# A change to a kernel

A Trainium2 kernel in raw Bass. Each change is traced through the code before it is run; then its result is given, and at the end why.

## The inputs

From the reference program:

~~~python
kernel_name = 'mk_gnn_resnorm_d2_gnn_r8_73b5a0'
~~~

The reference program's inputs, by name, type and shape:

~~~text
x: float32 [12500, 128]
src: int32 [200000]
dst: int32 [200000]
L0_gnn_W_heads: float32 [8, 128, 64]
L0_gnn_a_heads: float32 [8, 128]
L0_gnn_gamma_h: float32 [8, 64]
L0_gnn_beta_h: float32 [8, 64]
L0_gnn_W_out: float32 [512, 128]
L0_gnn_a_out: float32 [256]
L0_gnn_gamma_o: float32 [128]
L0_gnn_beta_o: float32 [128]
L0_gnn_W_res: float32 [128, 128]
L0_gnn_b_res: float32 [128]
L1_gnn_Wl0: float32 [128, 128]
L1_gnn_Wr0: float32 [128, 128]
L1_gnn_b0: float32 [128]
L1_gnn_g0: float32 [128]
L1_gnn_be0: float32 [128]
L1_gnn_rm0: float32 [128]
L1_gnn_rv0: float32 [128]
L1_gnn_Wl1: float32 [128, 128]
L1_gnn_Wr1: float32 [128, 128]
L1_gnn_b1: float32 [128]
L1_gnn_g1: float32 [128]
L1_gnn_be1: float32 [128]
L1_gnn_rm1: float32 [128]
L1_gnn_rv1: float32 [128]
~~~

## The kernel

This version passes the check below. Parts that the changes do not touch are left out, as marked.

~~~python
from contextlib import ExitStack
import numpy as np
import concourse.bass as bass
from concourse import mybir
F32 = mybir.dt.float32
I32 = mybir.dt.int32
I16 = mybir.dt.int16
BF16 = mybir.dt.bfloat16
ALU = mybir.AluOpType
ACT = mybir.ActivationFunctionType
AX = mybir.AxisListType.X
ds = bass.ds
N = 12500
E = 200000
D = 128
H = 8
DH = 64
NP_ = 125
NT = N // NP_
TC = 4
CH = TC * NP_
NC = N // CH
EP = 125
ET = E // EP
TH = 8
# ... lines 26 to 28 left out
WIN = 22
NS = 5
SN = N // NS
NV = NS + 1
WHOLE = NS
SW = SN + WIN
NW = N + WIN
HP = H // 2
# ... lines 37 to 41 left out
SLOPE = 0.2
BN_EPS = 1e-5
LN_EPS = 1e-5
DEN_EPS = 1e-10
TINY = 1.2e-38
BIG = 1e30
class Links:
    def __init__(self, eng, sem, base=0):
        self.eng, self.sem, self.base, self.k = eng, sem, base, 0
    def __call__(self, ins):
        self.k += 1
        ins.then_inc(self.sem, 1)
        self.eng.wait_ge(self.sem, self.base + self.k)
def by_chunk(eng, *stages):
    with eng.Fori(0, NC // 2) as i:
        for stage in stages:
            for u in range(2):
                stage(i * 2, u)
    for stage in stages[:len(stages) * (NC % 2)]:
        stage(NC - 1, 0)
def gnn_kernel(nc, x, src_t, dst_t, dst, W_heads, a_heads, gamma_h, beta_h, W_out, a_out, gamma_o, beta_o,
               W_res, b_res, Wl0, Wr0, b0, g0, be0, rm0, rv0, Wl1, Wr1, b1, g1, be1, rm1, rv1, out):
    ctx = ExitStack()
    with ctx:
        def sb(name, shape, dt=F32):
            return ctx.enter_context(nc.sbuf_tensor(name, shape, dt))
        def psb(name, shape):
            return ctx.enter_context(nc.psum_tensor(name, shape, F32))
        def part(buf, p, at, *dims):
            n = int(np.prod(dims))
            names = "abc"[:len(dims)]
            v = buf[0:p, at:at + n]
            if len(dims) == 1:
                return v
            return v.rearrange(f"p ({' '.join(names)}) -> p {' '.join(names)}", **dict(zip(names, dims)))
        def sem(name):
            return ctx.enter_context(nc.semaphore(name))
        def dram(name, shape, dt=F32):
            return nc.dram_tensor(name, shape, dt).ap()
        t_gat0 = dram("t_gat0", (N, ROW0))
        t_gat1 = dram("t_gat1", (N, ROW1))
        t_sage0 = dram("t_sage0", (N, D))
# ... lines 84 to 97 stand in the diff
        basef = sb("basef", [EP, NV, NPAIR], I16)
        basei = acc[0:EP, 2048:2048 + NV * NPAIR].bitcast(I32)
# ... lines 100 to 115 left out
        smax = sb("smax", [EP, TH, H])
# ... lines 117 to 120 left out
        ident = sb("ident", [128, 128])
        identb = sb("identb", [128, 128], BF16)
# ... lines 123 to 129 stand in the diff
        wa = sb("wa", [128, 2 * H])
        prod = acc[:, 0:HP * D]
        woa = sb("woa", [128, HP, D + 2])
        wob = part(acc, 128, 16768, HP, D + 2)
# ... lines 134 to 142 left out
        brow = sb("brow", [1, D + 2])
        bres = sb("bres", [1, D])
        w_a = sb("w_a", [128, D])
        w_b = sb("w_b", [128, D])
        stg = sb("stg", [128, 2, CH])
        vrow = stg[:, :, :].rearrange("p u n -> p (u n)")[:, 0:5 * D].rearrange("p (i n) -> p i n", i=5)
# ... lines 149 to 157 stand in the diff
        nres = part(acc, NP_, 5120, NT, K0)
        nw3 = acc[0:NP_, 7168:7168 + NT * 3 * K0 // 2].bitcast(BF16).rearrange("p (t k) -> p t k", t=NT)
# ... lines 160 to 172 left out
        xt = part(acc, NP_, 12544, 2, TC, D)
        ht = part(acc, NP_, 12544 + 2 * TC * D, 2, TC, D)
        zt = part(acc, NP_, 12544 + 4 * TC * D, 2, TC, D)
        rowb = part(acc, NP_, 12544 + 4 * TC * D, 2, TC, ROW0)
# ... lines 177 to 189 stand in the diff
        cst = sem("cst")
        cst_l = sem("cst_l")
        alone = sem("alone")
        phase = sem("phase")
        sp_in = sem("sp_in")
# ... lines 195 to 203 left out
        mx_diag = sem("mx_diag")
        mx_bc = sem("mx_bc")
# ... lines 206 to 212 stand in the diff
        idx_in = [sem(f"idx_in{i}") for i in range(2)]
        rows_in = [sem(f"rows_in{i}") for i in range(2)]
# ... lines 215 to 228 left out
        fl_ps = sem("fl_ps")
        fl_sb = sem("fl_sb")
# ... lines 231 to 246 stand in the diff
        ENGINES = 5
        def phase_end(eng, k):
            eng.drain().then_inc(phase, 1)
            eng.wait_ge(phase, ENGINES * k)
        def node_ranges(eng, spec, run, after=None):
# ... lines 252 to 278 left out
        def value(eng, reg, most=MAX_HALVES):
# ... lines 280 to 309 left out
            def store(e, u):
                eng.wait_ge(S["row"], e + (u + 1 + primed))
                eng.dma_start(rows_of(table, e + u), src[:, u, :, 0:width]).then_inc(S[f"out{u}"], 16)
            def stored(e, u):
                eng.wait_ge(S[f"out{u}"], e * 8 + 16)
                eng.sem_inc(S["stored"], 1)
            by_chunk(eng, store, stored)
        @block.gpsimd
        def _(eng):
# ... lines 319 to 322 left out
            eng.memset(ones[:, :], 1.0).then_inc(cst, 1)
            eng.memset(zeros[:, :], 0.0).then_inc(cst, 1)
            link(eng.memset(ident[:, :], 0.0))
            link(eng.memset(sel[:, :, :], 0.0))
            eng.affine_select(out=ident[:, :], in_=ident[:, :], compare_op=ALU.not_equal, fill=1.0, base=0,
# ... lines 328 to 335 stand in the diff
                     allow_small_or_imprecise_dtypes=True).then_inc(cst, 1)
            eng.iota(pidx[:, 1:2], pattern=[[0, 1]], base=SB, channel_multiplier=-1,
                     allow_small_or_imprecise_dtypes=True).then_inc(cst, 1)
            eng.sem_inc(adx_ready, 2)
            eng.sem_inc(sums_ps, 2 * PAIRS)
            eng.sem_inc(sums_used, 2 * PAIRS)
            eng.sem_inc(rhs_ready, PAIRS)
# ... lines 343 to 349 stand in the diff
            pool_store(eng, n_x, 0, rowb, t_gat0, ROW0)
            phase_end(eng, 2)
# ... lines 352 to 371 left out
        def sp_pass(eng, spec, regs, bases):
# ... lines 373 to 377 left out
            def run(s0, v, lo, hi, w0):
# ... lines 379 to 402 left out
                for half in range(2):
# ... lines 404 to 411 stand in the diff
                    eng.dma_start(y1_d[p, :, ds(s * SN + ck * CH, CH)], stg[:, u, :]).then_inc(fl_out[u], 16)
                    for k in ([i - 1] if i else []) + ([i] if i == NCHUNK - 1 else []):
                        eng.wait_ge(fl_out[k % 2], s * (16 * NCHUNK // 2) + 16 * (k // 2 + 1))
                        eng.sem_inc(fl_free, 1)
            node_ranges(eng, spec, run, after)
        def sp_node(eng, S, first, second=None):
            def load(e, u):
                eng.wait_ge(S["stored"], e + (u + 1))
                eng.dma_start(xt[:, u, :, :], rows_of(first, e + u)).then_inc(S[f"in{u}"], 16)
                if second is not None:
                    eng.dma_start(ht[:, u, :, :], rows_of(second, e + u)).then_inc(S[f"in{u}"], 16)
            by_chunk(eng, load)
        def chunk(src, at):
            return src[:, :, ds(at, CH)].rearrange("c p n -> p c n")
        @block.sync
        def _(eng):
# ... lines 428 to 433 left out
            def load(dst_, src_, **kw):
                eng.dma_start(dst_, src_, **kw).then_inc(sp_in, 16)
                n_in[0] += 1
            def store(dst_, src_):
                eng.dma_start(dst_, src_).then_inc(sp_out, 16)
                n_out[0] += 1
# ... lines 440 to 460 left out
            eng.wait_ge(sp_in, 16 * n_in[0])
            phase_end(eng, 1)
# ... lines 463 to 505 stand in the diff
            phase_end(eng, 8)
            sp_pass(eng, S0, regs, bases)
            phase_end(eng, 9)
            def sage_weights(Wl, Wr, vectors):
# ... lines 510 to 513 left out
                eng.wait_ge(sp_in, 16 * n_in[0])
# ... lines 515 to 522 left out
            sp_node(eng, n_fin[2], t_sage0, t_sage1)
# ... lines 524 to 530 stand in the diff
            def front(blk, half, first):
                f = count(eng, nf, MAX_HALVES)
                eng.wait_ge(oht_ps, f)
                eng.activation(oht[:, :, :], p_oht[0:3 * WIN, :, 0:EP], ACT.Copy).then_inc(oht_sb, 1)
            def main(blk, half, next_front):
                m = count(eng, nm, MAX_HALVES)
                eng.wait_ge(exp_arg, m)
                eng.activation(wgt[:, half, :, 0:h], s_d[:, :, 0:h], ACT.Exp).then_inc(wgt_ready, 1)
                next_front()
            def after(s):
                for i in range(NCHUNK):
                    u = i % 2
                    eng.wait_ge(fl_ps, s * NCHUNK + (i + 1))
# ... lines 544 to 558 stand in the diff
                cols = acc[:, ds((e + u) * CH, CH)]
                if affine:
                    ins = eng.activation(aT[:, u, :], cols, ACT.Identity, bias=shf[:, 0:1], scale=scl[:, 0:1])
                else:
                    ins = eng.activation(aT[:, u, :], cols, ACT.Copy)
                ins.then_inc(S["acp"], 1)
                eng.wait_ge(S["xps"], e + (u + 1))
                eng.activation(xT[:, u, :], psc[:, u, 0:CH], ACT.Copy).then_inc(S["xsb"], 1)
# ... lines 567 to 574 left out
        def _(eng):
            nf, nm, nxt = (eng.alloc_register(f"{n}_act") for n in ("nf", "nm", "nxt"))
            eng.reg_mov(nf, 0)
# ... lines 578 to 617 stand in the diff
            phase_end(eng, 11)
# ... lines 619 to 624 left out
        def pe_pass(eng, spec, regs):
# ... lines 626 to 685 left out
            def run(s0, v, lo, hi, w0):
# ... lines 687 to 691 left out
                for q in range(PAIRS):
# ... lines 693 to 704 stand in the diff
                eng.wait_ge(S["xsb"], e + (u + 1))
                for t in range(TC):
# ... lines 707 to 713 stand in the diff
                eng.wait_ge(S["xsb"], e + (u + 3))
# ... lines 715 to 722 stand in the diff
        @block.tensor
        def _(eng):
# ... lines 725 to 728 left out
            eng.wait_ge(cst, 8)
            eng.wait_ge(cand_ready, 1)
            eng.transpose(p_den[0:NCAND, 0:SB], cand[:, :], ident[0:SB, 0:SB]).then_inc(cand_t, 1)
            eng.wait_ge(lh_col, 1)
            eng.matmul(p_adx[0:1, 0:NCAND], ccol[:, 0:1], ident[0:NCAND, 0:NCAND], start=True, stop=True).then_inc(lh_row, 1)
            phase_end(eng, 1)
# ... lines 735 to 759 stand in the diff
                last = eng.matmul(p_den[0:1, 0:D + 2], shf[:, p:p + 1], woa[:, p, :], start=(p == 0), stop=(p == HP - 1))
# ... lines 761 to 768 stand in the diff
                    for p in range(HP):
# ... lines 770 to 807 stand in the diff
                self.eng, self.sem, self.reg, self.k = eng, sem_, reg, 0
                self.base = eng.snap(reg, min_val=0, max_val=16 * MAX_HALVES)
            def __call__(self, ins):
                self.k += 1
                ins.then_inc(self.sem, 1)
                self.eng.wait_ge(self.sem, self.base + self.k)
            def end(self):
                self.eng.reg_add(self.reg, self.reg, self.k)
        def dve_pass(eng, spec, regs, bases):
# ... lines 817 to 821 left out
            def run(s0, v, lo, hi, w0):
# ... lines 823 to 883 left out
                def add_sums(half, before=None):
                    kk = count(eng, nk, MAX_HALVES)
                    link = DynLinks(eng, dve_w, nl)
                    for q in range(PAIRS):
                        if before:
                            before(q)
                        at = eng.snap(bases[q], min_val=0, max_val=spec["cols"])
# ... lines 891 to 897 stand in the diff
                        link(eng.tensor_tensor(a, a, sums(q, h).rearrange("p (h j) -> p h j", h=h), ALU.add))
                        eng.sem_inc(sums_used, 1)
# ... lines 900 to 907 left out
            def after(s):
# ... lines 909 to 911 left out
                eng.sem_inc(rng_done, 1)
                for i in range(NCHUNK):
                    p, ck = i % HP, i // HP
# ... lines 915 to 922 stand in the diff
        def _(eng):
            regs = [eng.alloc_register(f"{n}_dve") for n in ("nb", "nf", "nm", "nk", "nxt", "nl")]
            bases = [eng.alloc_register(f"base_dve{q}") for q in range(PAIRS)]
            for r in regs:
# ... lines 927 to 946 stand in the diff
                    link(eng.tensor_copy(nw3[:, :, r * k:(r + 1) * k], rest))
                    if r < 2:
                        link(tt(nres[:, :, 0:k], rest, nw3[:, :, r * k:(r + 1) * k], ALU.subtract))
                        rest = nres[:, :, 0:k]
                eng.sem_inc(win_ready, 1)
# ... lines 952 to 1009 left out
            def score_rows(e, u):
                eng.wait_ge(S[f"in{u}"], e * 8 + 16)
                eng.tensor_copy(rowb[:, u, :, 0:D], xt[:, u, :, :])
                eng.wait_ge(S["mps"], e + (u + 3))
                sc = psa[0:NP_, u, 0:TC * 2 * H].rearrange("p (t k) -> p t k", t=TC)
                eng.tensor_copy(rowb[:, u, :, D:D + H], sc[:, :, 0:H]).then_inc(S["row"], 1)
# ... lines 1016 to 1052 stand in the diff
            def inverse_sqrt(out_, var, eps, k):
                link(ts(out_, var, eps, None, ALU.add))
                eng.sem_inc(sqrt_arg, 1)
# ... lines 1056 to 1067 left out
            eng.sem_inc(bn_ready, 1)
            eng.wait_ge(bias_ps, 1)
# ... lines 1070 to 1084 stand in the diff
            link(eng.memset(smax[:, :, :], -BIG))
            link(eng.memset(s1col[:, :], float(N)))
# ... lines 1087 to 1094 stand in the diff
                cols = acc[:, ds((e + u) * CH, CH)]
# ... lines 1096 to 1114 stand in the diff
                    own(last)
                    eng.sem_inc(alone, 1)
                    for t in range(TC):
                        last = eng.bn_aggr(lnmv[:, u, t, :], lnst[:, u, t, :])
                    own(last)
                    own(ts(lnr[:, u, :], lnmv[:, u, :, 1], LN_EPS, None, ALU.add))
                    eng.sem_inc(S["var"], 1)
                def scale(e, u):
                    own = Links(eng, S["own_b"], (e + u) * 2)
                    eng.wait_ge(S["std"], e + (u + 1))
                    own(eng.reciprocal(lnr[:, u, :], lnr[:, u, :]))
                    for t in range(TC):
                        z = zt[:, u, t, :]
                        last = ts(z, z, lnmv[:, u, t, 0:1], lnr[:, u, t:t + 1], ALU.subtract, ALU.mult)
# ... lines 1129 to 1156 stand in the diff
                inverse_sqrt(rv_, rv_, BN_EPS, k)
                link(tt(g_, g_, rv_, ALU.mult))
                link(tt(w_a[:, :], w_a[:, :], g_, ALU.mult))
                link(tt(w_b[:, :], w_b[:, :], g_, ALU.mult))
# ... lines 1161 to 1187 stand in the diff
    from concourse.bass_utils import run_bass_kernel_spmd
    def by_tile(a):
# ... lines 1190 to 1211 left out
~~~

## The check

Each version is built for the chip and then run in the instruction-level simulator with its race detector on. The run must end, and the outputs must be finite and agree with the reference within bounds. A version can fail by a data race, a semaphore race, a deadlock, NaN or inf, wrong values, a read of memory that it has not written, or a refusal by the build. The simulator fills memory that was never written with NaN and refuses most reads of bytes that still belong to an earlier tile. The race detector takes semaphore waits and drains, with what follows from them, as order. Queue order serves between TensorE's matmuls and transposes, except in the row-tile case below; on another engine it does not order a compute instruction's write after an earlier compute instruction's read, whatever the distance. It also counts as data races, when nothing orders them, two engines on one PSUM bank and 32-partition quadrant, reads included; two matmuls from different row tiles of one tiling mode into one bank and quadrant; and two Pool instructions in which different Q7 cores both read or both write the same 16 partitions, the cores being counted from each operand's start partition. A wait on an engine's compute instruction covers its earlier compute instructions. Most reads of SBUF or PSUM bytes last written under another tensor's name are refused, padding included.

## Change 1, to the kernel above

~~~diff
--- before.py
+++ after.py
@@ -84,14 +84,14 @@
         t_sage1 = dram("t_sage1", (N, D))
         win0_d = dram("win0_d", (3, NW, K0), BF16)
         win1_d = dram("win1_d", (3, NW, K1), BF16)
-        dsc0_d = dram("dsc0_d", (H, N))
-        dsc1_d = dram("dsc1_d", (1, N))
-        den0_d = dram("den0_d", (H, N))
+        bnd0_d = dram("bnd0_d", (NP_, NT * H))
+        bnd1_d = dram("bnd1_d", (NP_, NT))
         y1_d = dram("y1_d", (HP, D, N))
         base_d = dram("base_d", (NV, NPAIR), I32)
         baser_d = dram("baser_d", (NV, NPAIR), I32)
         acc = sb("acc", [128, H * SW])
-        den = sb("den", [H, NW])
+        den = sb("den", [3 * H, NW])
+        recT = den[:, :].bitcast(BF16)
         acc8 = acc[:, :].rearrange("p (h n) -> p h n", h=H)
         dstf = sb("dstf", [EP, ET], I16)
         dsti = acc[0:EP, 0:ET].bitcast(I32)
@@ -123,7 +123,10 @@
         iota_w = sb("iota_w", [EP, WIN])
         ones = sb("ones", [128, CH])
         zeros = sb("zeros", [128, 128])
-        sel = sb("sel", [H, HP, 128])
+        sel = part(acc, 3 * H, 17800, HP, 128)
+        selb = sb("selb", [3 * H, HP, 128], BF16)
+        onesb = sb("onesb", [3, 128], BF16)
+        rcnt = sb("rcnt", [NP_, NT])
         w_sb = acc[:, 14400:14400 + H * DH].rearrange("p (h j) -> p h j", h=H)
         wz = sb("wz", [128, H, 128])
         a_bc = acc[:, 16384:16384 + 2 * H * DH].rearrange("p (h j) -> p h j", h=H)
@@ -149,9 +152,7 @@
         col1 = sb("col1", [128, 2 * H])
         amax = sb("amax", [128, H])
         a8 = sb("a8", [H, 1])
-        m8 = sb("m8", [H, 1])
         t8 = sb("t8", [H, H])
-        big8 = sb("big8", [H, 128])
         nsc = part(acc, NP_, 0, NT, 2 * H)
         nwin = part(acc, NP_, 2048, NT, K0)
         nlr = part(acc, NP_, 4096, NT, H)
@@ -177,13 +178,17 @@
         xT = part(acc, 128, 16768, 2, CH)
         aT = part(acc, 128, 16768 + 2 * CH, 2, CH)
         y1 = part(acc, 128, 8192, 2, HP, CH)
-        d8, q8, e8, r8 = (part(acc, H, 12544 + 2 * CH * i, 2, CH) for i in range(4))
+        dslot = part(acc, H, 12544, 2, CH)
+        bnode, dnode, rest = (part(acc, NP_, at, NT * H) for at in (13600, 18488, 15700))
+        rparts = acc[0:NP_, 17288:17288 + NT * 3 * H // 2].bitcast(BF16).rearrange("p (t k) -> p t k", t=NT)
+        rslot = acc[0:NP_, 16600:16600 + TC * 3 * H].bitcast(BF16).rearrange("p (u t k) -> p u t k", u=2, t=TC)
         lnst = sb("lnst", [NP_, 2, TC, 6])
         lnmv = sb("lnmv", [NP_, 2, TC, 2])
         lnr = sb("lnr", [NP_, 2, TC])
         psa = psb("psa", [128, 4, 512])
         psc = psb("psc", [128, 4, 512])
         p_oht = psc[:, 0, :].bitcast(BF16).rearrange("p (t n) -> p t n", t=TH)
+        p_turn = [psc[:, u, :].bitcast(BF16).rearrange("p (t n) -> p t n", t=2 * TC) for u in range(2)]
         p_adx = psc[:, 1, :]
         p_den = psc[:, 2, :]
         p_dens = (psc[:, 2, :], psc[:, 3, :])
@@ -206,7 +211,6 @@
         win_ready = sem("win_ready")
         sqrt_arg = sem("sqrt_arg")
         sqrt_done = sem("sqrt_done")
-        m_ready = sem("m_ready")
         bn_ready = sem("bn_ready")
         bias_ps = sem("bias_ps")
         bias_sb = sem("bias_sb")
@@ -231,16 +235,15 @@
         fl_out = [sem(f"fl_out{i}") for i in range(2)]
         fl_free = sem("fl_free")
         rng_done = sem("rng_done")
-        den_out = sem("den_out")
         def phase_sems(name, plain, primed=()):
             S = {k: sem(f"{name}_{k}") for k in tuple(plain) + tuple(primed)}
             S["primed"] = [S[k] for k in primed]
             return S
-        n_x = phase_sems("n_x", ("in0", "in1", "xps", "row", "out0", "out1"), ("xsb", "mps", "msb", "asb", "stored"))
-        n_bn = phase_sems("n_bn", ("in0", "in1", "add", "bound", "expd", "rec", "bc", "row", "stat", "own", "out0", "out1"))
-        n_msg = phase_sems("n_msg", ("in0", "in1", "out0", "out1"), ("mps", "row", "msb", "dsb", "used", "stored"))
-        n_gn = phase_sems("n_gn", ("in0", "in1", "add", "bound", "expd", "rec", "bc", "own"), ("row",))
-        n_c = [phase_sems(f"n_c{k}", ("rec", "bc", "own")) for k in range(2)]
+        n_x = phase_sems("n_x", ("in0", "in1", "xps", "row", "out0", "out1"), ("xsb", "mps", "msb", "stored"))
+        n_bn = phase_sems("n_bn", ("in0", "in1", "bc"), ("row", "stat"))
+        n_msg = phase_sems("n_msg", ("in0", "in1", "bc", "out0", "out1"), ("nrm", "mps", "row", "msb", "stored"))
+        n_gn = phase_sems("n_gn", ("bc",), ("row",))
+        n_den = [phase_sems(f"n_d{k}", ("cp", "dif", "ex", "parts", "rs"), ("ps", "dn", "tps", "rt")) for k in range(3)]
         n_fin = [phase_sems(f"n_f{k}", ("in0", "in1", "xps", "acp", "var", "std", "row", "own_a", "own_b", "out0", "out1"),
                             ("xsb", "mps", "msb", "stored")) for k in range(3)]
         block = ctx.enter_context(nc.Block())
@@ -328,8 +331,12 @@
                               pattern=[[-1, 128]], channel_multiplier=1).then_inc(cst, 1)
             for r in range(2):
                 v = sel[:, :, r * DH:(r + 1) * DH]
-                eng.affine_select(out=v, in_=v, compare_op=ALU.not_equal, fill=1.0, base=-r,
-                                  pattern=[[-2, HP], [0, DH]], channel_multiplier=1).then_inc(cst, 1)
+                for k in range(3):
+                    ins = eng.affine_select(out=v, in_=v, compare_op=ALU.not_equal, fill=1.0, base=-H * k - r,
+                                            pattern=[[-2, HP], [0, DH]], channel_multiplier=1)
+                    if k < 2:
+                        link(ins)
+                ins.then_inc(cst, 1)
             eng.iota(iota_w[:, :], pattern=[[1, WIN]], base=0, channel_multiplier=0,
                      allow_small_or_imprecise_dtypes=True).then_inc(cst, 1)
             eng.iota(pidx[:, 0:1], pattern=[[0, 1]], base=1, channel_multiplier=1,
@@ -343,7 +350,7 @@
             eng.sem_inc(den_ps, 1)
             eng.sem_inc(fl_sb, 2)
             eng.sem_inc(fl_free, 2)
-            for S in (n_x, n_bn, n_msg, n_gn, *n_fin):
+            for S in (n_x, n_bn, n_msg, n_gn, *n_den, *n_fin):
                 for s_ in S["primed"]:
                     eng.sem_inc(s_, 2)
             phase_end(eng, 1)
@@ -404,8 +411,6 @@
                     eng.wait_ge(idx_in[half], value(eng, ni) * 16)
                 eng.sem_inc(alone, 1)
             def after(s):
-                eng.wait_ge(rng_done, s + 1)
-                eng.dma_start(den0_d[:, ds(s * SN, SN)], den[:, 0:SN]).then_inc(den_out, 16)
                 for i in range(NCHUNK):
                     p, ck, u = i % HP, i // HP, i % 2
                     eng.wait_ge(fl_sb, s * NCHUNK + (i + 1 + 2))
@@ -463,43 +468,31 @@
             sp_node(eng, n_x, x)
             eng.wait_ge(win_ready, 1)
             store_windows(win0_d, K0)
-            eng.wait_ge(n_x["asb"], NC + 2)
-            store(dsc0_d, den[:, 0:N])
+            store(bnd0_d, bnode)
             eng.wait_ge(sp_out, 16 * n_out[0])
             phase_end(eng, 2)
             sp_pass(eng, G0, regs, bases)
-            eng.wait_ge(den_out, 16 * NS)
             phase_end(eng, 3)
-            S = n_bn
+            load(bnode[:, :], bnd0_d)
             def load_chunk(e, u):
-                eng.dma_start(y1[:, u, :, :], chunk(y1_d, (e + u) * CH)).then_inc(S[f"in{u}"], 16)
-                eng.dma_start(d8[:, u, :], den0_d[:, ds((e + u) * CH, CH)]).then_inc(S[f"in{u}"], 16)
-                eng.dma_start(q8[:, u, :], dsc0_d[:, ds((e + u) * CH, CH)]).then_inc(S[f"in{u}"], 16)
-            def store_chunk(e, u):
-                eng.wait_ge(S["row"], e + (u + 1))
-                eng.dma_start(chunk(y1_d, (e + u) * CH), y1[:, u, :, :]).then_inc(S[f"out{u}"], 16)
-            def chunk_free(e, u):
-                eng.wait_ge(S["stat"], e + (u + 1))
-                eng.wait_ge(S[f"out{u}"], e * 8 + 16)
-                eng.sem_inc(alone, 1)
-            by_chunk(eng, load_chunk, store_chunk, chunk_free)
+                eng.wait_ge(n_bn["stat"], e + (u + 1))
+                eng.dma_start(y1[:, u, :, :], chunk(y1_d, (e + u) * CH)).then_inc(n_bn[f"in{u}"], 16)
+            by_chunk(eng, load_chunk)
+            eng.wait_ge(sp_in, 16 * n_in[0])
             phase_end(eng, 4)
             def load_again(e, u):
-                eng.wait_ge(n_msg["used"], e + (u + 1))
+                eng.wait_ge(n_msg["mps"], e + (u + 1))
                 eng.dma_start(y1[:, u, :, :], chunk(y1_d, (e + u) * CH)).then_inc(n_msg[f"in{u}"], 16)
             by_chunk(eng, load_again)
             eng.wait_ge(win_ready, 2)
             store_windows(win1_d, K1)
-            store(dsc1_d, den[0:1, 0:N])
+            store(bnd1_d, bnode[:, 0:NT])
             eng.wait_ge(sp_out, 16 * n_out[0])
             phase_end(eng, 5)
             sp_pass(eng, G1, regs, bases)
             phase_end(eng, 6)
+            load(bnode[:, 0:NT], bnd1_d)
             load(w_a[:, :], W_res)
-            def load_scores(e, u):
-                eng.wait_ge(n_gn["row"], e + (u + 1))
-                eng.dma_start(q8[0:1, u, :], dsc1_d[:, ds((e + u) * CH, CH)]).then_inc(n_gn[f"in{u}"], 16)
-            by_chunk(eng, load_scores)
             eng.wait_ge(sp_in, 16 * n_in[0])
             phase_end(eng, 7)
             sp_node(eng, n_fin[0], x)
@@ -524,7 +517,9 @@
             phase_end(eng, 14)
         LOADS_1 = 16 * 11
         LOADS_T = 16 * 13
-        LOADS_10 = LOADS_T + 16 + 16 * 7
+        LOADS_4 = LOADS_T + 16
+        LOADS_7 = LOADS_4 + 16
+        LOADS_10 = LOADS_7 + 16 + 16 * 7
         LOADS_13 = LOADS_10 + 16 * 7
         def act_pass(eng, spec, nf, nm, nxt):
             h = spec["heads"]
@@ -544,15 +539,24 @@
                     eng.wait_ge(fl_free, s * NCHUNK + (i + 1))
                     eng.activation(stg[:, u, :], psa[:, u, 0:CH], ACT.Copy).then_inc(fl_sb, 1)
             node_ranges(eng, spec, lambda s0, v, lo, hi, w0: halves(eng, lo, hi, nxt, front, main), after)
-        def act_bound(eng, S, h, loads):
-            eng.wait_ge(m_ready, 1 if h == H else 2)
-            def add(e, u):
-                eng.wait_ge(S[f"in{u}"], e * (8 * loads) + 16 * loads)
-                eng.activation(e8[0:h, u, :], q8[0:h, u, :], ACT.Identity, bias=a8[0:h, 0:1]).then_inc(S["add"], 1)
-            def exponential(e, u):
-                eng.wait_ge(S["bound"], e + (u + 1))
-                eng.activation(e8[0:h, u, :], r8[0:h, u, :], ACT.Exp, bias=m8[0:h, 0:1], scale=-1.0).then_inc(S["expd"], 1)
-            by_chunk(eng, add, exponential)
+        def act_den(eng, S, h):
+            def copy(e, u):
+                eng.wait_ge(S["ps"], e + (u + 1))
+                eng.activation(dslot[0:h, u, :], den[0:h, ds((e + u) * CH, CH)], ACT.Copy).then_inc(S["cp"], 1)
+            by_chunk(eng, copy)
+        def act_reciprocals(eng, S, h):
+            eng.wait_ge(S["dif"], 1)
+            eng.activation(rest[:, 0:NT * h], rest[:, 0:NT * h], ACT.Exp, scale=-1.0).then_inc(S["ex"], 1)
+            eng.wait_ge(S["parts"], 1)
+            def chunk_parts(e, u):
+                eng.wait_ge(S["tps"], e + (u + 1))
+                eng.activation(rslot[:, u, :, 0:3 * h], rparts[:, ds((e + u) * TC, TC), 0:3 * h],
+                               ACT.Copy).then_inc(S["rs"], 1)
+            def turned(e, u):
+                eng.wait_ge(S["tps"], e + (u + 3))
+                eng.activation(recT[0:3 * h, ds((e + u) * CH, CH)].rearrange("p (t n) -> p t n", t=TC),
+                               p_turn[u][0:3 * h, 0:TC, 0:NP_], ACT.Copy).then_inc(S["rt"], 1)
+            by_chunk(eng, chunk_parts, turned)
         def act_node(eng, S, affine, norm):
             def copies(e, u):
                 eng.wait_ge(S["mps"], e + (u + 1))
@@ -578,40 +582,43 @@
             eng.reg_mov(nm, 0)
             eng.wait_ge(cst, 8)
             eng.activation(identb[:, :], ident[:, :], ACT.Copy)
+            eng.activation(selb[:, :, :], sel[:, :, :], ACT.Copy)
+            eng.activation(onesb[:, :], ones[0:3, 0:128], ACT.Copy)
             phase_end(eng, 1)
             S = n_x
             def copy_x(e, u):
                 eng.wait_ge(S["mps"], e + (u + 1))
                 eng.wait_ge(S["xps"], e + (u + 1))
                 eng.activation(xT[:, u, :], psc[:, u, 0:CH], ACT.Copy).then_inc(S["xsb"], 1)
-            def copy_scores(e, u):
-                eng.wait_ge(S["mps"], e + (u + 3))
-                eng.activation(den[:, ds((e + u) * CH, CH)], psc[0:H, 2 + u, 0:CH], ACT.Copy).then_inc(S["asb"], 1)
-            by_chunk(eng, copy_x, copy_scores)
+            by_chunk(eng, copy_x)
             phase_end(eng, 2)
             act_pass(eng, G0, nf, nm, nxt)
             phase_end(eng, 3)
-            act_bound(eng, n_bn, H, 3)
+            act_den(eng, n_den[0], H)
+            act_reciprocals(eng, n_den[0], H)
             act_sqrt(eng, scl[:, :], 1)
             phase_end(eng, 4)
             S = n_msg
             def copy_rows(e, u):
                 eng.wait_ge(S["mps"], e + (u + 3))
                 eng.wait_ge(S["stored"], e + (u + 1))
-                eng.wait_ge(S["msb"], e + (u + 1))
-                eng.activation(rowb[:, u, :, 0:D + 2].rearrange("p (a b) k -> p a b k", a=2),
-                               psa[0:NP_, 2 * u:2 * u + 2, 0:2 * (D + 2)].rearrange("p a (b k) -> p a b k", b=2),
-                               ACT.Copy).then_inc(S["row"], 1)
+                products = psa[0:NP_, 2 * u:2 * u + 2, 0:2 * (D + 2)].rearrange("p a (b k) -> p a b k", b=2)
+                eng.activation(nsc[:, ds((e + u) * TC, TC), 0:2].rearrange("p (a b) k -> p a b k", a=2),
+                               products[:, :, :, D:D + 2], ACT.Copy).then_inc(S["msb"], 1)
+                eng.activation(rowb[:, u, :, 0:D + 1].rearrange("p (a b) k -> p a b k", a=2),
+                               products[:, :, :, 0:D + 1], ACT.Copy).then_inc(S["row"], 1)
             by_chunk(eng, copy_rows)
             phase_end(eng, 5)
             act_pass(eng, G1, nf, nm, nxt)
             phase_end(eng, 6)
-            act_bound(eng, n_gn, 1, 1)
+            act_den(eng, n_den[1], 1)
+            act_reciprocals(eng, n_den[1], 1)
             act_sqrt(eng, scl[:, 0:1], 2)
             phase_end(eng, 7)
             act_node(eng, n_fin[0], True, True)
             phase_end(eng, 8)
             phase_end(eng, 9)
+            act_den(eng, n_den[2], 1)
             act_sqrt(eng, vrow[:, 4, :], 3)
             phase_end(eng, 10)
             act_node(eng, n_fin[1], False, False)
@@ -693,12 +700,30 @@
                     eng.matmul(sums(q, h), zeros[:, :], ones[:, 0:h * WIN], start=True, stop=True).then_inc(sums_ps, 1)
                 halves(eng, lo, hi, nxt, front, main)
             node_ranges(eng, spec, run, after)
-        def pe_max(eng, h, k, spread):
+        def pe_max(eng, h, k):
             eng.wait_ge(mx_part, k)
             eng.transpose(p_den[0:h, 0:EP], col1[0:EP, 0:h], ident[0:EP, 0:EP]).then_inc(mx_t, 1)
-            if spread:
-                eng.wait_ge(mx_diag, spread)
-                eng.matmul(p_adx[:, 0:h], ones[0:h, 0:128], t8[0:h, 0:h], start=True, stop=True).then_inc(mx_bc, 1)
+            eng.wait_ge(mx_diag, k)
+            eng.matmul(p_adx[:, 0:h], ones[0:h, 0:128], t8[0:h, 0:h], start=True, stop=True).then_inc(mx_bc, 1)
+        def pe_den(eng, S, h):
+            def turn(e, u):
+                eng.wait_ge(S["dn"], e + (u + 1))
+                eng.wait_ge(S["cp"], e + (u + 1))
+                for t in range(TC):
+                    last = eng.transpose(psa[0:NP_, u, t * h:(t + 1) * h], dslot[0:h, u, t * NP_:(t + 1) * NP_],
+                                         ident[0:h, 0:h])
+                last.then_inc(S["ps"], 1)
+            by_chunk(eng, turn)
+        def pe_reciprocals(eng, S, h):
+            def turn(e, u):
+                eng.wait_ge(S["rt"], e + (u + 1))
+                eng.wait_ge(S["rs"], e + (u + 1))
+                for t in range(TC):
+                    last = eng.transpose(p_turn[u][0:3 * h, t, 0:NP_], rslot[:, u, t, 0:3 * h], identb[0:NP_, 0:NP_])
+                last.then_inc(S["tps"], 1)
+            by_chunk(eng, turn)
+            eng.wait_ge(S["rt"], NC + 2)
+            eng.sem_inc(alone, 1)
         def pe_transpose(eng, S, tile, loads):
             def stage(e, u):
                 eng.wait_ge(S[f"in{u}"], e * (8 * loads) + 16 * loads)
@@ -707,7 +732,7 @@
                     last = eng.transpose(psc[:, u, t * NP_:(t + 1) * NP_], tile[:, u, t, :], ident[0:NP_, 0:NP_])
                 last.then_inc(S["xps"], 1)
             return stage
-        def pe_node(eng, S, tile, loads, left_w, right_w, bias):
+        def pe_node(eng, S, tile, loads, left_w, right_w, bias, split):
             def products(e, u):
                 eng.wait_ge(S["msb"], e + (u + 1))
                 eng.wait_ge(S["acp"], e + (u + 1))
@@ -715,8 +740,9 @@
                 for t in range(TC):
                     o = psa[0:NP_, u, t * D:(t + 1) * D]
                     cols = slice(t * NP_, (t + 1) * NP_)
-                    eng.matmul(o, aT[:, u, cols], left_w, start=True, stop=False)
-                    eng.matmul(o, xT[:, u, cols], right_w, start=False, stop=False)
+                    left_o = psa[0:NP_, 2 + u, t * D:(t + 1) * D] if split else o
+                    eng.matmul(left_o, aT[:, u, cols], left_w, start=True, stop=split)
+                    eng.matmul(o, xT[:, u, cols], right_w, start=split, stop=False)
                     last = eng.matmul(o, ones[0:1, 0:NP_], bias, start=False, stop=True)
                 last.then_inc(S["mps"], 1)
             by_chunk(eng, pe_transpose(eng, S, tile, loads), products)
@@ -735,25 +761,28 @@
             S = n_x
             def node_scores(e, u):
                 eng.wait_ge(S["msb"], e + (u + 1))
-                eng.wait_ge(S["asb"], e + (u + 1))
                 eng.wait_ge(S["xsb"], e + (u + 3))
                 for t in range(TC):
-                    eng.matmul(psa[0:NP_, u, t * 2 * H:(t + 1) * 2 * H], xT[:, u, t * NP_:(t + 1) * NP_], wa[:, :],
-                               start=True, stop=True)
-                eng.matmul(psc[0:H, 2 + u, 0:CH], wa[:, H:2 * H], xT[:, u, :], start=True, stop=True).then_inc(S["mps"], 1)
+                    last = eng.matmul(psa[0:NP_, u, t * 2 * H:(t + 1) * 2 * H], xT[:, u, t * NP_:(t + 1) * NP_],
+                                      wa[:, :], start=True, stop=True)
+                last.then_inc(S["mps"], 1)
             by_chunk(eng, pe_transpose(eng, S, xt, 1), node_scores)
-            eng.wait_ge(S["asb"], NC + 2)
-            pe_max(eng, H, 1, 1)
+            eng.wait_ge(S["xsb"], NC + 2)
+            pe_max(eng, H, 1)
             phase_end(eng, 2)
             pe_pass(eng, G0, regs)
             phase_end(eng, 3)
-            pe_max(eng, H, 2, 0)
-            S = n_bn
+            pe_max(eng, H, 2)
+            pe_den(eng, n_den[0], H)
+            pe_reciprocals(eng, n_den[0], H)
+            def spread_chunk(banks, e, u):
+                for p in range(HP):
+                    last = eng.matmul(banks[:, p, 0:CH], selb[:, p, :], recT[:, ds((e + u) * CH, CH)],
+                                      start=True, stop=True)
+                return last
             def spread_heads(e, u):
-                eng.wait_ge(S["rec"], e + (u + 1))
-                for p in range(HP):
-                    last = eng.matmul((psa, psc)[u][:, p, 0:CH], sel[:, p, :], r8[:, u, :], start=True, stop=True)
-                last.then_inc(S["bc"], 1)
+                eng.wait_ge(n_bn["row"], e + (u + 1))
+                spread_chunk((psa, psc)[u], e, u).then_inc(n_bn["bc"], 1)
             by_chunk(eng, spread_heads)
             eng.wait_ge(bn_ready, 1)
             for p in range(HP):
@@ -761,8 +790,11 @@
             last.then_inc(bias_ps, 1)
             phase_end(eng, 4)
             S = n_msg
+            def spread_again(e, u):
+                eng.wait_ge(S["nrm"], e + (u + 2))
+                spread_chunk(psc, e, u).then_inc(S["bc"], 1)
             def messages(e, u):
-                eng.wait_ge(S[f"in{u}"], e * 8 + 16)
+                eng.wait_ge(S["nrm"], e + (u + 3))
                 eng.wait_ge(S["row"], e + (u + 1))
                 for t in range(TC):
                     o = psa[0:NP_, 2 * u + t // 2, (t % 2) * (D + 2):(t % 2 + 1) * (D + 2)]
@@ -770,38 +802,32 @@
                         eng.matmul(o, y1[:, u, p, t * NP_:(t + 1) * NP_], wob[:, p, :], start=(p == 0), stop=False)
                     last = eng.matmul(o, ones[0:1, 0:NP_], brow[:, :], start=False, stop=True)
                 last.then_inc(S["mps"], 1)
-                eng.wait_ge(S["dsb"], e + (u + 1))
-                o = psc[0:1, u, 0:CH]
-                for p in range(HP):
-                    eng.matmul(o, wob[:, p, D + 1:D + 2], y1[:, u, p, :], start=(p == 0), stop=False)
-                eng.matmul(o, brow[:, D + 1:D + 2], ones[0:1, 0:CH], start=False, stop=True).then_inc(S["used"], 1)
-            by_chunk(eng, messages)
-            eng.wait_ge(S["dsb"], NC + 2)
-            pe_max(eng, 1, 3, 2)
+            by_chunk(eng, spread_again, messages)
+            pe_max(eng, 1, 3)
             phase_end(eng, 5)
             pe_pass(eng, G1, regs)
             phase_end(eng, 6)
-            pe_max(eng, 1, 4, 0)
-            def spread_row(S):
-                def spread(e, u):
-                    eng.wait_ge(S["rec"], e + (u + 1))
-                    eng.matmul(psa[:, u, 0:CH], ones[0:1, 0:128], r8[0:1, u, :], start=True, stop=True).then_inc(S["bc"], 1)
-                by_chunk(eng, spread)
-            spread_row(n_gn)
+            pe_max(eng, 1, 4)
+            pe_den(eng, n_den[1], 1)
+            pe_reciprocals(eng, n_den[1], 1)
+            def spread_row(e, u):
+                eng.wait_ge(n_gn["row"], e + (u + 1))
+                eng.matmul(psa[:, u, 0:CH], onesb[:, :], recT[0:3, ds((e + u) * CH, CH)],
+                           start=True, stop=True).then_inc(n_gn["bc"], 1)
+            by_chunk(eng, spread_row)
             phase_end(eng, 7)
-            pe_node(eng, n_fin[0], xt, 1, ident[:, :], w_a[:, :], bres[:, :])
+            pe_node(eng, n_fin[0], xt, 1, ident[:, :], w_a[:, :], bres[:, :], False)
             phase_end(eng, 8)
             pe_pass(eng, S0, regs)
             phase_end(eng, 9)
-            spread_row(n_c[0])
+            pe_den(eng, n_den[2], 1)
             phase_end(eng, 10)
-            pe_node(eng, n_fin[1], xt, 1, w_a[:, :], w_b[:, :], brow[:, 0:D])
+            pe_node(eng, n_fin[1], xt, 1, w_a[:, :], w_b[:, :], brow[:, 0:D], True)
             phase_end(eng, 11)
             pe_pass(eng, S1, regs)
             phase_end(eng, 12)
-            spread_row(n_c[1])
             phase_end(eng, 13)
-            pe_node(eng, n_fin[2], ht, 2, w_a[:, :], w_b[:, :], brow[:, 0:D])
+            pe_node(eng, n_fin[2], ht, 2, w_a[:, :], w_b[:, :], brow[:, 0:D], True)
             phase_end(eng, 14)
         class DynLinks:
             def __init__(self, eng, sem_, reg):
@@ -891,7 +917,7 @@
                         a = acc_v[:, :, ds(at, WIN)]
                         eng.wait_ge(sums_ps, kk * PAIRS + (q + 1 + PAIRS))
                         if spec["count"]:
-                            dn = den[0:h, ds(at, WIN)]
+                            dn = den[0:h, ds(at + s0, WIN)]
                             eng.tensor_tensor(dn, dn, p_dens[half][0:h, q * WIN:(q + 1) * WIN],
                                               ALU.add).then_inc(dve_w, 1)
                             link.k += 1
@@ -915,8 +941,7 @@
                     eng.wait_ge(fl_ps, s * NCHUNK + (i + 1))
                     end = SW if ck == NFC - 1 else (ck + 1) * CH
                     link(eng.memset(acc8[:, 2 * p:2 * p + 2, ck * CH:end], 0.0))
-                eng.wait_ge(den_out, s * 16 + 16)
-                link(eng.memset(den[:, 0:SW], 0.0))
+                link(eng.tensor_scalar(den[0:H, ds(s * SN + SN, WIN)], ones[0:H, 0:WIN], 0.0, None, ALU.mult))
                 eng.sem_inc(alone, 1)
             node_ranges(eng, spec, run, after)
         @block.vector
@@ -927,20 +952,19 @@
                 eng.reg_mov(r, 0)
             link = Links(eng, dve_l)
             ts, tt = eng.tensor_scalar, eng.tensor_tensor
-            def dve_max(h, src, k, spread):
+            def dve_max(h, src, k):
                 eng.tensor_reduce(col1[0:EP, 0:h], src.rearrange("p m h -> p h m"), axis=AX, op=ALU.max).then_inc(mx_part, 1)
                 eng.wait_ge(mx_t, k)
-                top = a8 if spread else m8
-                link(eng.tensor_reduce(top[0:h, :], p_den[0:h, 0:EP], axis=AX, op=ALU.max))
-                if spread:
-                    ts(t8[0:h, 0:h], ident[0:h, 0:h], a8[0:h, 0:1], None, ALU.mult).then_inc(mx_diag, 1)
-                    eng.wait_ge(mx_bc, spread)
-                    link(eng.tensor_copy(amax[:, 0:h], p_adx[:, 0:h]))
+                link(eng.tensor_reduce(a8[0:h, :], p_den[0:h, 0:EP], axis=AX, op=ALU.max))
+                ts(t8[0:h, 0:h], ident[0:h, 0:h], a8[0:h, 0:1], None, ALU.mult).then_inc(mx_diag, 1)
+                eng.wait_ge(mx_bc, k)
+                link(eng.tensor_copy(amax[:, 0:h], p_adx[:, 0:h]))
             def window_rows(h):
                 sc, k = nsc[:, :, h:2 * h], 2 * h + 1
                 link(tt(nlr[:, :, 0:h], sc, amax[0:NP_, 0:h].unsqueeze(1).to_broadcast([NP_, NT, h]), ALU.add))
                 link(eng.scalar_tensor_tensor(nwin[:, :, h:2 * h], nlr[:, :, 0:h], SLOPE, nlr[:, :, 0:h], ALU.mult, ALU.max))
                 link(eng.tensor_copy(nwin[:, :, 0:h], sc))
+                link(eng.tensor_copy(bnode[:, 0:NT * h].rearrange("p (t h) -> p t h", h=h), nwin[:, :, h:2 * h]))
                 link(eng.memset(nwin[:, :, 2 * h:2 * h + 1], 1.0))
                 rest = nwin[:, :, 0:k]
                 for r in range(3):
@@ -1016,37 +1040,54 @@
                 eng.tensor_copy(nsc[:, ds((e + u) * TC, TC), :], sc).then_inc(S["msb"], 1)
             by_chunk(eng, score_rows)
             eng.wait_ge(S["msb"], NC + 2)
-            dve_max(H, nsc[:, :, 0:H], 1, 1)
+            dve_max(H, nsc[:, :, 0:H], 1)
             window_rows(H)
             phase_end(eng, 2)
             clear_sums(True)
             dve_pass(eng, G0, regs, bases)
             phase_end(eng, 3)
-            dve_max(H, smax[:, :, :], 2, 0)
-            eng.sem_inc(m_ready, 1)
-            def reciprocals(S, h, dens):
-                def bound(e, u):
-                    eng.wait_ge(S["add"], e + (u + 1))
-                    a = e8[0:h, u, :]
-                    eng.scalar_tensor_tensor(r8[0:h, u, :], a, SLOPE, a, ALU.mult, ALU.max).then_inc(S["bound"], 1)
-                def inverse(e, u):
-                    own = Links(eng, S["own"], (e + u) * 3)
-                    eng.wait_ge(S["expd"], e + (u + 1))
-                    own(eng.scalar_tensor_tensor(d8[0:h, u, :], e8[0:h, u, :], DEN_EPS, dens(e, u), ALU.mult, ALU.add))
-                    own(ts(d8[0:h, u, :], d8[0:h, u, :], TINY, None, ALU.max))
-                    own(eng.reciprocal(r8[0:h, u, :], d8[0:h, u, :]))
-                    eng.sem_inc(S["rec"], 1)
-                return bound, inverse
+            dve_max(H, smax[:, :, :], 2)
+            def denominators(S, h):
+                def keep(e, u):
+                    eng.wait_ge(S["ps"], e + (u + 3))
+                    ts(dnode[:, ds((e + u) * (TC * h), TC * h)], psa[0:NP_, u, 0:TC * h], 1.0, None,
+                       ALU.mult).then_inc(S["dn"], 1)
+                by_chunk(eng, keep)
+                eng.wait_ge(S["dn"], NC + 2)
+                eng.sem_inc(alone, 1)
+            def reciprocals(S, h, loads):
+                def by_node(buf):
+                    return buf[:, 0:NT * h].rearrange("p (t h) -> p t h", h=h)
+                eng.wait_ge(sp_in, loads)
+                link(tt(by_node(rest), by_node(bnode), amax[0:NP_, 0:h].unsqueeze(1).to_broadcast([NP_, NT, h]),
+                        ALU.subtract))
+                eng.sem_inc(S["dif"], 1)
+                eng.wait_ge(S["ex"], 1)
+                dn = dnode[:, 0:NT * h]
+                link(eng.scalar_tensor_tensor(dn, rest[:, 0:NT * h], DEN_EPS, dn, ALU.mult, ALU.add))
+                link(ts(dn, dn, TINY, None, ALU.max))
+                link(eng.reciprocal(dn, dn))
+                left = by_node(dnode)
+                for r in range(3):
+                    part_r = rparts[:, :, r * h:(r + 1) * h]
+                    link(eng.tensor_copy(part_r, left))
+                    if r < 2:
+                        link(tt(by_node(rest), left, part_r, ALU.subtract))
+                        left = by_node(rest)
+                eng.sem_inc(S["parts"], 1)
+            denominators(n_den[0], H)
+            reciprocals(n_den[0], H, LOADS_4)
             def normalise_heads(e, u):
                 S = n_bn
+                eng.wait_ge(S[f"in{u}"], e * 8 + 16)
                 eng.wait_ge(S["bc"], e + (u + 1))
                 yv = y1[:, u, :, :]
                 tt(yv, yv, (psa, psc)[u][:, :, 0:CH], ALU.mult).then_inc(S["row"], 1)
-                eng.wait_ge(S["row"], e + (u + 1))
+                eng.wait_ge(S["row"], e + (u + 3))
                 for p in range(HP):
                     last = eng.bn_stats(stats[:, p, ds(e + u, 1), :].rearrange("p o k -> p (o k)"), y1[:, u, p, :])
                 last.then_inc(S["stat"], 1)
-            by_chunk(eng, *reciprocals(n_bn, H, lambda e, u: d8[:, u, :]), normalise_heads)
+            by_chunk(eng, normalise_heads)
             eng.drain().then_inc(dve_l, 1)
             link.k += 1
             eng.wait_ge(dve_l, link.k)
@@ -1070,15 +1111,14 @@
             link(eng.tensor_copy(brow[:, :], p_den[0:1, 0:D + 2]))
             phase_end(eng, 4)
             S = n_msg
-            def keep_scores(e, u):
-                eng.wait_ge(S["row"], e + (u + 3))
-                ts(nsc[:, ds((e + u) * TC, TC), 0:2], rowb[:, u, :, D:D + 2], 1.0, None, ALU.mult).then_inc(S["msb"], 1)
-                eng.wait_ge(S["used"], e + (u + 3))
-                ts(den[0:1, ds((e + u) * CH, CH)], psc[0:1, u, 0:CH], 1.0, None, ALU.mult).then_inc(S["dsb"], 1)
-            by_chunk(eng, keep_scores)
+            def normalise_again(e, u):
+                eng.wait_ge(S[f"in{u}"], e * 8 + 16)
+                eng.wait_ge(S["bc"], e + (u + 1))
+                yv = y1[:, u, :, :]
+                tt(yv, yv, psc[:, :, 0:CH], ALU.mult).then_inc(S["nrm"], 1)
+            by_chunk(eng, normalise_again)
             eng.wait_ge(S["msb"], NC + 2)
-            dve_max(1, nsc[:, :, 0:1], 3, 2)
-            eng.wait_ge(S["dsb"], NC + 2)
+            dve_max(1, nsc[:, :, 0:1], 3)
             window_rows(1)
             phase_end(eng, 5)
             clear_sums(True)
@@ -1087,8 +1127,9 @@
             link(eng.memset(roff[:, :], 0.0))
             dve_pass(eng, G1, regs, bases)
             phase_end(eng, 6)
-            dve_max(1, smax[:, :, 0:1], 4, 0)
-            eng.sem_inc(m_ready, 1)
+            dve_max(1, smax[:, :, 0:1], 4)
+            denominators(n_den[1], 1)
+            reciprocals(n_den[1], 1, LOADS_7)
             def normalise(e, u):
                 S = n_gn
                 eng.wait_ge(S["bc"], e + (u + 1))
@@ -1096,19 +1137,27 @@
                 tt(cols, cols, psa[:, u, 0:CH], ALU.mult).then_inc(S["row"], 1)
                 eng.wait_ge(S["row"], e + (u + 3))
                 eng.bn_stats(stats[:, 0, ds(e + u, 1), :].rearrange("p o k -> p (o k)"), cols)
-            by_chunk(eng, *reciprocals(n_gn, 1, lambda e, u: den[0:1, ds((e + u) * CH, CH)]), normalise)
+            by_chunk(eng, normalise)
             eng.drain().then_inc(dve_l, 1)
             link.k += 1
             eng.wait_ge(dve_l, link.k)
             batch_norm(1, go[:, :], bo[:, :], 2)
             phase_end(eng, 7)
-            def layer_norm(S):
+            def product(bank):
+                return psa[0:NP_, bank, 0:TC * D].rearrange("p (t n) -> p t n", t=TC)
+            def means_and_rest(own, e, u):
+                z = zt[:, u, :, :]
+                own(tt(z, product(2 + u), rcnt[:, ds((e + u) * TC, TC)].unsqueeze(2).to_broadcast([NP_, TC, D]), ALU.mult))
+                own(tt(z, z, product(u), ALU.add))
+            def layer_norm(S, split):
                 def centre(e, u):
-                    own = Links(eng, S["own_a"], (e + u) * 4)
+                    own = Links(eng, S["own_a"], (e + u) * (6 if split else 4))
                     eng.wait_ge(S["mps"], e + (u + 3))
                     eng.wait_ge(S["stored"], e + (u + 1))
                     z = zt[:, u, :, :]
-                    own(tt(z, psa[0:NP_, u, 0:TC * D].rearrange("p (t n) -> p t n", t=TC), xt[:, u, :, :], ALU.add))
+                    if split:
+                        means_and_rest(own, e, u)
+                    own(tt(z, z if split else product(u), xt[:, u, :, :], ALU.add))
                     eng.sem_inc(S["msb"], 1)
                     for t in range(TC):
                         last = eng.bn_stats(lnst[:, u, t, :], zt[:, u, t, :])
@@ -1129,28 +1178,12 @@
                     own(last)
                     eng.sem_inc(S["row"], 1)
                 by_chunk(eng, centre, scale)
-            layer_norm(n_fin[0])
+            layer_norm(n_fin[0], False)
             phase_end(eng, 8)
             clear_sums(True)
             link(eng.memset(roff[:, :], 0.0))
             dve_pass(eng, S0, regs, bases)
             phase_end(eng, 9)
-            def neighbour_means(S, first):
-                def inverse(e, u):
-                    own = Links(eng, S["own"], (e + u) * (3 if first else 1))
-                    cnt = den[0:1, ds((e + u) * CH, CH)]
-                    if first:
-                        own(ts(d8[0:1, u, :], cnt, 1.0, None, ALU.max))
-                        own(eng.reciprocal(r8[0:1, u, :], d8[0:1, u, :]))
-                        own(ts(cnt, r8[0:1, u, :], 1.0, None, ALU.mult))
-                    else:
-                        own(ts(r8[0:1, u, :], cnt, 1.0, None, ALU.mult))
-                    eng.sem_inc(S["rec"], 1)
-                def scale(e, u):
-                    eng.wait_ge(S["bc"], e + (u + 1))
-                    cols = acc[:, ds((e + u) * CH, CH)]
-                    tt(cols, cols, psa[:, u, 0:CH], ALU.mult)
-                by_chunk(eng, inverse, scale)
             def fold(loads, k):
                 eng.wait_ge(sp_in, loads)
                 b_, g_, be_, rm_, rv_ = (vrow[:, i, :] for i in range(5))
@@ -1161,27 +1194,28 @@
                 link(tt(b_, b_, rm_, ALU.subtract))
                 link(tt(b_, b_, g_, ALU.mult))
                 link(tt(brow[:, 0:D], b_[0:1, :], be_[0:1, :], ALU.add))
-            neighbour_means(n_c[0], True)
+            denominators(n_den[2], 1)
+            link(ts(rcnt[:, :], dnode[:, 0:NT], 1.0, None, ALU.max))
+            link(eng.reciprocal(rcnt[:, :], rcnt[:, :]))
             fold(LOADS_10, 3)
             phase_end(eng, 10)
             S = n_fin[1]
             def relu(e, u):
                 eng.wait_ge(S["mps"], e + (u + 3))
                 eng.wait_ge(S["stored"], e + (u + 1))
-                ts(zt[:, u, :, :], psa[0:NP_, u, 0:TC * D].rearrange("p (t n) -> p t n", t=TC), 0.0, None,
-                   ALU.max).then_inc(S["row"], 1)
-                eng.wait_ge(S["row"], e + (u + 1))
+                own = Links(eng, S["own_a"], (e + u) * 2)
+                means_and_rest(own, e, u)
                 eng.sem_inc(S["msb"], 1)
+                ts(zt[:, u, :, :], zt[:, u, :, :], 0.0, None, ALU.max).then_inc(S["row"], 1)
             by_chunk(eng, relu)
             phase_end(eng, 11)
             clear_sums(False)
             link(eng.memset(roff[:, :], 0.0))
             dve_pass(eng, S1, regs, bases)
             phase_end(eng, 12)
-            neighbour_means(n_c[1], False)
             fold(LOADS_13, 4)
             phase_end(eng, 13)
-            layer_norm(n_fin[2])
+            layer_norm(n_fin[2], True)
             phase_end(eng, 14)
 def kernel(x, src, dst, **weights):
     import concourse.bacc as bacc
~~~

### Trace

1. Hunks in order.
- DRAM: `dsc0_d`, `dsc1_d`, `den0_d` become `bnd0_d` (125, 800) and `bnd1_d` (125, 100). `den` grows from 8 to 24 partitions, with bf16 view `recT` (24 rows).
- `sel` moves into `acc` at 17800..18311 on 24 partitions. `selb`, `onesb`, `rcnt` are new; `m8`, `big8` go.
- `d8/q8/e8/r8` become `dslot` 12544..13543, `bnode` 13600..14399, `dnode` 18488..19287, `rest` 15700..16499, `rparts` 17288..18487, `rslot` 16600..16695. `p_turn` views psc banks 0 and 1.
- Semaphores: `m_ready`, `den_out`, `asb`, `dsb`, `used` go; `n_den[0..2]` and `nrm` come.
- Pool builds `sel` in three bands. SP loads and stores change. ACT gains `act_den`, `act_reciprocals`; PE gains `pe_den`, `pe_reciprocals` and split products; DVE gains `denominators`, `reciprocals`.
- DVE pass: `den` is indexed by absolute column, and a window is cleared per range.

2. Space. `den` [24, 12522] fp32 reserves the same 50088 bytes per partition as before. `sel` frees 4*128*4 = 2048 bytes. New: `selb` 1024, `onesb` 256, `rcnt` 400. `m8` 4 and `big8` 512 are freed. 1680 added against 2564 freed, so use shrinks. `acc` is 8*(2500+22) = 20176 columns; `dnode` ends at 19288, so it fits.

3. Does the `acc` layout overlap during phase 1? `sel` 17800..18311 and `wob` 16768 + 4*130 = 17288. `w_sb` is 14400..14911, `a_bc` 16384..17407. `sel` overlaps none of these. `basei` starts at 2048 with NV*NPAIR columns; `dsti` is 0..1599. NPAIR is not printed, but `basef` holds six rows of it; from E/EP = 1600 tiles, in pairs, 6*800 = 4800 columns from 2048 stay below 17800. `sel` is read on ACT into `selb` in phase 1 after `cst` 8. Other left-out names in `acc` cannot be checked.

4. Does `cst` still reach 8 as before? The increments are ones, zeros, ident select, two sel, iota_w, two pidx: 8. The `sel` select runs k = 0, 1, 2 with `link` for k<2, and the third increments `cst`. For r=0 the third touches columns 0..63, for r=1 64..127; they are disjoint. Fill is 1.0 where p - 8k - r - 2*hp == 0, so p = 8k + 2hp + r. Correct for three parts by 8 heads. `sel` memset is linked. `ones[0:3,0:128]` is valid. ACT writes three outputs with `phase_end` draining.

5. Names: `sel` is part of tensor `acc`, written by memset first. `rest` in the Vector block: `window_rows` assigns local `rest`, which shadows the outer only inside that function. In `reciprocals` `rest` is outer. Closed. In `reciprocals`, `left` and `part_r` are local.

6. Phase 2. `bnode` 13600..14399 for the DVE write in `window_rows`. `xt` covers 12544 + 2*4*128 = 13567; `ht` 13568..14591; `zt`, `rowb` from 14592. `ht` is not used in n_x, so `bnode` is free there. `rowb` is 2*4*ROW0, with ROW0 about 128+8 or more: 14592 + 1088 or so, under `xT` 16768. `bnode` is written after `nwin` by `link`, ahead of `eng.sem_inc(win_ready, 1)`. SP waits `win_ready` 1 before `store(bnd0_d, bnode)`. Ordered. The value: `nwin[:, :, h:2h]` is leaky(sc + amax), then `rest` in dif = bnode - amax... What is the sum's scale factor meant to be? Before: m = lrelu(dscore + a8) with a8 the max of source scores, and den + DEN_EPS*exp(-(bound) + m8), where m8 was the max of `smax`. Thus eps * exp(m8 - bound). Now amax after `dve_max(H, smax, 2)` is that max: exp(-(bnode - amax)). Equal. `amax` is overwritten only after `window_rows` used it, in phase 4. Good.

7. `pe_max` waits `mx_diag` k and increments `mx_bc`; k = 1,2,3,4 on both sides, each once. `p_adx` is psc bank 1 and `p_den` bank 2. At k=1, psc bank 1 was read by ACT `copy_x`; PE waits `xsb` NC+2 = 27 (primed 2 + 25). All copies done. `nsc` is complete from `msb` NC+2 on DVE, which then triggers `mx_part`. At k=2, psc bank 1 follows a phase barrier. `t8` rewritten at k=2: PE read it at k=1, and DVE waited `mx_bc`. `a8` similarly.

8. k=3 in phase 5: does `p_adx`, bank 1, collide with DVE reading psc in `normalise_again`? PE's `mx_part` 3 follows DVE's `msb` wait NC+2, and DVE's own earlier reads complete before `mx_part` increments; a wait on an engine's compute instruction covers its earlier compute instructions. `p_den` too.

9. Phase 4, `pe_den(n_den[0], H)`: by_chunk runs stage turn(i*2,0), turn(i*2,1). `dn` primed 2, so wait e+u+1: for chunks 0 and 1, 1 and 2, already met; chunk 2 needs 3, i.e. one keep done, that of chunk 0. Right slot. ACT `copy`: waits `ps` >= e+u+1, primed 2; chunk 2 needs 3, meaning PE's turn of chunk 0 done. PE waits `cp` e+u+1 (unprimed), so chunk 0's copy first. DVE `keep` waits `ps` e+u+3 = chunk done. Output psa[0:125, u, t*8..]: four transposes into 32 columns of one bank. Input [8,125] transposed with ident[0:8,0:8], output [125, 8]. Legal; fp32. Each transpose uses start, and nothing accumulates.
psa's prior use is before the barrier. At k=2 `pe_max` used psc only.

10. `dnode` 18488..19287 holds 25*32 = 800 columns. Order: node n = chunk*500 + t*125 + p; dnode column (chunk*4+t)*8+h. That matches `by_node`. Does `bnode` have the same layout? `nsc[:, ds((e+u)*TC, TC)]`, yes t = chunk*4+t with p in-chunk, if `rows_of` loads x that way; `cols = slice(t*NP_...)` of xT is from tile t. y columns n are chunk*500 + t*125 + p; for y1 the transposed message columns give dst node order and `rows_of` must give (t p). Passing `pe_node` multiplies aT columns with xT per same cols, so it agrees.

11. `denominators` ends with the wait `dn` >= 27, which makes keeps complete, then `reciprocals` waits sp_in LOADS_4 = LOADS_T + 16. SP: `load(bnode, bnd0_d)` is the first load after LOADS_T, provided 13 loads earlier. Then LOADS_7 adds `bnd1`, and LOADS_10 = LOADS_7 + 16 (W_res) + 7*16. Previously LOADS_10 was LOADS_T+16+7*16, so consistent. But `wait_ge(sp_in, LOADS_7)` in phase 7: SP issues the load of `bnode` and then `load(w_a)` on the same semaphore. LOADS_7 = LOADS_4 + 16 is one load's worth with two loads in flight.
The DMA page says a wait on a semaphore shared by two DMAs in flight can pass before the first has fully landed, because the second's engine completions fill the count. In phase 7 SP issues `load(bnode[:, 0:NT], bnd1_d)` then immediately `load(w_a[:, :], W_res)` with no wait between. `bnode` has 125 partitions, `w_a` 128. DVE waits for LOADS_7, reached by any mix of increments. Then it reads `bnode`. Two loads each adding 16: the wait for 16 more can be met by w_a's 16. This is exactly a wait which different increments can meet.

12. Does anything else order it? DVE in phase 7 before: `dve_max` and `denominators` wait on PE and ACT only. `phase_end(eng, 6)` comes before the loads. SP's `eng.wait_ge(sp_in, 16 * n_in[0])` comes after both, but signals only at phase 7's end. So nothing separates them. In phase 4 the load is alone on sp_in: `load_chunk` uses n_bn's semaphores. So phase 4 closes.

13. Is it also a data race? With w_a's increments counted first, the read of `bnode` by `tt(by_node(rest), by_node(bnode), ...)` is unordered with the DMA write. The detector might name it either way: the fault is a wait met by different increments. LOADS_10 and LOADS_13 wait for all loads of their phase, if the seven loads are all issued, so no further excess; LOADS_1, on earlier lines, is left out.

14. Other places briefly. `act_reciprocals`: `chunk_parts` copies rparts bf16 to `rslot` after `tps` e+u+1 (primed); `turned` waits e+u+3, writes recT in chunk columns. recT overlays `den`; den's reads ended, since `dif` follows `dn` complete, whose last transposes followed all `cp`. recT columns 0..12499 of 25044 bf16. PE transposes bf16 to p_turn with 125 even-stride slots: row step 128 slots (1024/8) starts aligned, count 125 odd zeroes slot 125, unread. PE first waits `rt` e+u+1, primed. Closed.

15. `spread_chunk` phase 4: `row` primed; psa and psc banks alternate; PE has waited `rt` NC+2. psa's last reader was `keep`, complete before `dif`. `rslot` 16600..16695 and `rest` avoid `y1` 8192..12191. In phase 5 `spread_again` reads recT, `nrm` primed: chunk 0 waits 2, chunk 1 waits 3, after chunk 0's multiply has read psc. The single psc set is thus serialised, and PE reaches bc for chunk 1 before messages. No cycle.

16. Phase 10: `rcnt` from counts, and `den` absolute with count in the S0 pass; recT of phase 7 is cleared by `clear_sums(True)`, whose body is left out. The two halves of `den` beyond row 8 are never read uncleared.

17. Forecast: the build should finish, early phases should stand, and phase 7's `wait_ge(sp_in, LOADS_7)` is the first fault. Two unordered DMAs, `bnode` and `w_a`, share `sp_in`, and a threshold between them can be met by either. That reads as a semaphore race, with a data race on `bnode` as its consequence.

Verdict before the run: it fails with a semaphore race (chance of passing: 8 in 100).

### Result

The version failed with a semaphore race.

~~~text
SemaphoreRace: DVE (I-6189) waits for semaphore $104 sp_in >= 240, which can be met by SP (I-1782) (incremented it to 240) and also by SP (I-1783) (incremented it to 256): on hardware the wait may pass after either.
~~~

## Trying a fix

Steps 11 to 13 found this. `LOADS_7` is the 240 that DVE awaits on `sp_in`; SP's I-1782 and I-1783 are the `bnode` and `w_a` loads. The threshold must count both, 256, with `LOADS_10` kept at 368. `LOADS_4` counts a lone load and stands.

~~~diff
--- before.py
+++ after.py
@@ -519,6 +519,6 @@
         LOADS_T = 16 * 13
         LOADS_4 = LOADS_T + 16
-        LOADS_7 = LOADS_4 + 16
-        LOADS_10 = LOADS_7 + 16 + 16 * 7
+        LOADS_7 = LOADS_4 + 16 * 2
+        LOADS_10 = LOADS_7 + 16 * 7
         LOADS_13 = LOADS_10 + 16 * 7
         def act_pass(eng, spec, nf, nm, nxt):
~~~

At 256 the wait in phase 7 needs every increment of both loads, and the next loads on `sp_in` come only after the barriers that end the phase. SP issues `w_a` without waiting on DVE, so no cycle arises. `LOADS_10` and `LOADS_13` keep their values, and no space is added. The remaining risk is a later fault in the split products, the cleared `den` or values resting on left-out lines. Chance of passing: 82 in 100.

The patched version passed the check.

The run confirms that a threshold of 256 removes the race and that no second fault was hidden, in the simulator; the patched version was not run on a chip. The patch cures the fault: only both whole loads reach 256. It gives up the overlap of the `w_a` load with the start of `reciprocals` in phase 7. Nothing else of the change is lost, and `LOADS_10` stays the same.

## Why change 1 failed

The rule for a `>=` wait is that an increment which it did not count, and which could fill its count instead, must be ordered after the wait or after the increments that the wait counted. The `w_a` load was ordered after neither, so its increments could fill the count meant for `bnode`. The message names both loads, and the DMA page of the Trainium skill warns of such early completions and asks for one semaphore per in-flight slot.

Before the change, `w_a` was the only phase 7 load on `sp_in`, and no printed line of DVE waited on that semaphore there. A chip would be exposed too: the page reports stale reads on trn2 from this pattern.

The trace in hindsight. Step 11 decided it, with step 12 ruling out any other order. Step 13 is false in "LOADS_1, on earlier lines, is left out": `LOADS_1 = 16 * 11` is printed, 176. The data race that step 13 adds is a consequence of the same early wait, and the longer wait in the patched version removes it. Step 12 is false in "PE and ACT only": the printed waits of `dve_max` and `denominators` are on PE and on DVE's own semaphores. In step 6 the sum for `xt` is 13568, and 13567 is its last column. Neither slip bears on the fault. Step 3's size for NPAIR is a guess; step 10 on `rows_of` and step 16 on `clear_sums` rest on left-out lines.

To carry over. When a change leaves two DMAs in flight on one semaphore, recheck each wait that counts only one of them. Let the wait take the total of both, give each DMA its own semaphore, or order the DMA that is not counted after the wait or after the completion of the one that is.
